# A change to a kernel

A Trainium2 kernel in raw Bass. Each change is traced through the code before it is run; then its result is given, and at the end why.

## The inputs

From the reference program:

~~~python
kernel_name = 'mk_gnn_resnorm_d4_gnn_r32_0c920b'
~~~

The reference program's inputs, by name, type and shape:

~~~text
x: float32 [50000, 128]
src: int32 [25000]
dst: int32 [25000]
edge_type_8: int32 [25000]
edge_weight: float32 [25000]
L0_gnn_p: float32 [128]
L0_gnn_w_ih: float32 [384, 128]
L0_gnn_w_hh: float32 [384, 128]
L0_gnn_b_ih: float32 [384]
L0_gnn_b_hh: float32 [384]
L0_gnn_W0: float32 [128, 128]
L1_gnn_W_pre: float32 [128, 256]
L1_gnn_b_pre: float32 [128]
L1_gnn_W_post: float32 [128, 1664]
L1_gnn_b_post: float32 [128]
L1_gnn_W_lin: float32 [128, 128]
L1_gnn_b_lin: float32 [128]
L2_gnn_Wq: float32 [128, 128]
L2_gnn_bq: float32 [128]
L2_gnn_Wk: float32 [128, 128]
L2_gnn_bk: float32 [128]
L2_gnn_Wv: float32 [128, 128]
L2_gnn_bv: float32 [128]
L2_gnn_Wo: float32 [128, 128]
L2_gnn_bo: float32 [128]
L2_gnn_edge_bias: float32 [8, 8]
L2_gnn_W1: float32 [128, 128]
L2_gnn_b1: float32 [128]
L2_gnn_W2: float32 [128, 128]
L2_gnn_b2: float32 [128]
L2_gnn_g1: float32 [128]
L2_gnn_be1: float32 [128]
L2_gnn_g2: float32 [128]
L2_gnn_be2: float32 [128]
L3_gnn_Wm: float32 [257, 128]
L3_gnn_bm: float32 [128]
L3_gnn_W1: float32 [256, 128]
L3_gnn_b1: float32 [128]
L3_gnn_W2: float32 [128, 128]
L3_gnn_b2: float32 [128]
~~~

## The kernel

This version passes the check below. Parts that the changes do not touch are left out, as marked.

~~~python
from contextlib import ExitStack
import concourse.bass as bass
from concourse import mybir
F32 = mybir.dt.float32
BF16 = mybir.dt.bfloat16
I32 = mybir.dt.int32
U32 = mybir.dt.uint32
ALU = mybir.AluOpType
ACT = mybir.ActivationFunctionType
AX = mybir.AxisListType.X
P = 128
TPG = 4
GROUP = P * TPG
TOP = 128
HEADS = 8
# ... lines 16 to 18 left out
ROOT = float(P) ** -0.5
# ... lines 20 to 40 left out
def tiles(ap):
    return ap.rearrange("p (t f) -> p t f", t=TPG)
# ... lines 43 to 46 left out
def wait(eng, sem, count):
    if not (isinstance(count, int) and count == 0):
        eng.wait_ge(sem, count)
# ... lines 50 to 74 left out
class Mem:
# ... lines 76 to 82 left out
    def sb(self, name, shape, dt=F32):
        return self.nc.alloc_sbuf_tensor(name, shape, dt)
    def ps(self, name):
        return self.nc.alloc_psum_tensor(name, [P, 512], F32)
    def sem(self, name):
        return self.nc.alloc_semaphore(name)
    def sems(self, name, n):
        return [self.sem(f"{name}{k}") for k in range(n)]
class Norm:
    def __init__(self, mem, name, S, per, squares=True, stats=False, by_scalar=False):
        self.per, self.mem = per, mem
# ... lines 94 to 100 left out
        self.var = [mem.sb(f"{name}_var{s}", [P, TPG]) for s in range(S)]
        self.rstd = [mem.sb(f"{name}_rstd{s}", [P, TPG]) for s in range(S)]
        self.summed = mem.sems(name + "_summed", S)
        self.rooted = mem.sems(name + "_rooted", S)
# ... lines 105 to 108 left out
        self.normed = mem.sems(name + "_normed", S)
# ... lines 110 to 114 left out
    def square(self, act, i, s, j, y):
        wait(act, self.summed[s], i * self.per + j)
        act.activation(self.sq[s][:, :, 0:P], y, ACT.Square, scale=ROOT).then_inc(self.squared[s], 1)
    def sums(self, dve, i, s, j):
        wait(dve, self.squared[s], self.nth(i, j))
        dve.tensor_reduce(self.var[s][:], self.sq[s][:], AX, ALU.add).then_inc(self.summed[s], 1)
    def moments(self, dve, i, s, y):
# ... lines 122 to 128 left out
        dve.tensor_scalar(self.var[s][:], self.mv[s][:, :, 1], EPS, None, ALU.add).then_inc(self.summed[s], 1)
    def root(self, pool, i, s, j, minus_half):
        wait(pool, self.summed[s], self.nth(i, j))
        pool.tensor_tensor(self.rstd[s][:], self.var[s][:], minus_half[:], ALU.pow).then_inc(self.rooted[s], 1)
    def root_by_scalar(self, act, i, s, j):
        wait(act, self.summed[s], self.nth(i, j))
        act.activation(self.rstd[s][:], self.var[s][:], ACT.Sqrt).then_inc(self.rooted[s], 1)
    def scale_by_scalar(self, act, i, s, j, out, y):
        wait(act, self.rooted[s], self.nth(i, j))
# ... lines 138 to 140 left out
        ins.then_inc(self.normed[s], 1)
    def wait_for_root(self, dve, i, s, j):
        wait(dve, self.rooted[s], self.nth(i, j))
# ... lines 144 to 153 left out
    def scale(self, dve, i, s, j, out, y):
        self.wait_for_root(dve, i, s, j)
        dve.tensor_tensor(tiles(out), tiles(y), over(self.rstd[s][:], P), ALU.mult).then_inc(self.normed[s], 1)
    def scale_moments(self, dve, i, s, j, out, y):
# ... lines 158 to 162 left out
        ins.then_inc(self.normed[s], 1)
def transpose_tiles(pe, out, rows, ident):
    for t in range(TPG):
        mm = pe.transpose(out[:, t:GROUP:TPG], rows[:, t * P:(t + 1) * P], ident[:])
    return mm
def rows_matmul(pe, out, cols, w, start=False, stop=False):
    for t in range(TPG):
        mm = pe.matmul(out[:, t * P:(t + 1) * P], cols[:, t:GROUP:TPG], w,
                       start=start, stop=stop, skip_group_check=True)
    return mm
def const_rows(pe, out, W, c):
    pe.matmul(out[:], W.ones3[:], W.const[:, c, :, :], start=True, stop=False, skip_group_check=True)
def groups_of(ap):
    return ap.rearrange("(g p t) f -> g p (t f)", p=P, t=TPG)
class Weights:
    def __init__(self, nc):
        mem = Mem(nc)
        square = lambda name: mem.sb("w_" + name, [P, P])
        self.ident = square("ident")
        self.heads = square("heads")
        self.ones = square("ones")
        self.pna_src = square("pna_src")
        self.pna_dense = square("pna_dense")
# ... lines 186 to 194 left out
        self.w1b = square("w1b")
        self.w2_msg = square("w2_msg")
        self.msg_src = square("msg_src")
        self.g2 = square("g2")
        self.be2 = square("be2")
        self.bo = square("bo")
# ... lines 201 to 206 stand in the diff
        self.msg_w = mem.sb("w_msg_w", [1, P])
        self.const = mem.sb("w_const", [3, C_ROWS, TPG, P], BF16)
        self.ones3 = mem.sb("w_ones3", [3, P], BF16)
        self.minus_half = mem.sb("w_minus_half", [P, TPG])
        self.cols = mem.sb("w_cols", [P, 16])
        self.b1_ffn = mem.sb("w_b1_ffn", [P, 1])
        self.b1_msg = mem.sb("w_b1_msg", [P, 1])
# ... lines 214 to 219 stand in the diff
    raw_post = mem.sb("f_post", [P, 13 * P])
    raw = {n: mem.sb("f_" + n, [P, P]) for n in ("linT", "pre", "w1", "w2", "wo", "w1b", "w2m", "wdT")}
    bias8 = mem.sb("f_bias8", [3 * TYPES, HEADS])
    bias_wide = mem.sb("f_bias_wide", [3 * TYPES, P])
    crow = mem.sb("f_crow", [1, C_ROWS * P])
    crow3 = mem.sb("f_crow3", [3, C_ROWS * P])
# ... lines 226 to 230 left out
    tmp = mem.sb("f_tmp", [P, P])
    bank = [mem.ps(f"f_bank{k}") for k in range(8)]
    loaded, made, step = mem.sem("f_loaded"), mem.sem("f_pool_made"), mem.sem("f_vector_step")
    linT_centred, block_made, block_copied = mem.sem("f_linT_centred"), mem.sem("f_block_made"), mem.sem("f_block_copied")
# ... lines 235 to 237 left out
    loads = [
# ... lines 239 to 241 left out
        (W.pna_src[:], A["L1_W_pre_srcT"]), (W.wq[:], A["L2_Wq"]),
# ... lines 243 to 245 left out
        (W.bo[:], A["L2_bo"].to_broadcast([P, P])), (W.cols[:, 0:10], A["columns"]),
    ] + [(rows[0:1, k, :], A["rows"][k:k + 1, :]) for k in range(5)]
    loads += [(bias8[k * TYPES:(k + 1) * TYPES, :], A["L2_edge_bias"]) for k in range(3)] + [(W.split[:], A["split"])]
    cols = W.cols
    with nc.Block() as block:
        @block.sync
        def _(sp):
            for out, src in loads:
                sp.dma_start(out, src).then_inc(loaded, 16)
        @block.gpsimd
        def _(pool):
            heads = W.heads[:].rearrange("p (h d) -> p h d", h=HEADS)
            depth = P // HEADS
            pool.memset(W.ident[:], 1.0).then_inc(made, 1)
            pool.memset(W.heads[:], float(depth) ** -0.5).then_inc(made, 1)
            pool.memset(W.minus_half[:], -0.5).then_inc(made, 1)
            pool.memset(W.ones[:], 1.0).then_inc(made, 1)
            pool.memset(W.ones3[:], 1.0).then_inc(made, 1)
            pool.wait_ge(made, 5)
            pool.affine_select(out=W.ident[:], in_=W.ident[:], compare_op=ALU.is_equal, fill=0.0,
                               base=0, pattern=[[1, P]], channel_multiplier=-1).then_inc(made, 1)
            pool.affine_select(out=heads, in_=heads, compare_op=ALU.is_ge, fill=0.0, base=0,
                               pattern=[[-depth, HEADS], [0, depth]], channel_multiplier=1).then_inc(made, 1)
            pool.wait_ge(made, 7)
            pool.affine_select(out=heads, in_=heads, compare_op=ALU.is_ge, fill=0.0, base=depth - 1,
                               pattern=[[depth, HEADS], [0, depth]], channel_multiplier=-1).then_inc(made, 1)
        @block.vector
        def _(dve):
            steps = [0]
            def then(ins):
                ins.then_inc(step, 1)
                steps[0] += 1
                dve.wait_ge(step, steps[0])
            def centre(out, src):
                mean = sums[0:src.shape[0], :]
                then(dve.tensor_reduce(mean, src, AX, ALU.add))
                then(dve.tensor_scalar(mean, mean, -1.0 / P, None, ALU.mult))
                then(dve.tensor_scalar(out, src, mean, None, ALU.add))
            def constant(c, r):
                then(dve.tensor_copy(crow[:, c * P:(c + 1) * P], r))
            def split(out, x, member):
                n, m = x.shape
                high, middle, low, sum_ = (part3[k][0:n, 0:m] for k in range(4))
# ... lines 289 to 292 left out
                then(dve.tensor_copy(low, x))
                then(dve.tensor_scalar(sum_, high, member[0], None, ALU.mult))
                then(dve.scalar_tensor_tensor(sum_, middle, member[1], sum_, ALU.mult, ALU.add))
                then(dve.scalar_tensor_tensor(sum_, low, member[2], sum_, ALU.mult, ALU.add))
# ... lines 297 to 299 left out
            dve.wait_ge(made, 8)
# ... lines 301 to 310 left out
            then(dve.tensor_scalar(W.g1c[:], W.ident[:], cols[:, G1:G1 + 1], None, ALU.mult))
            centre(W.g1c[:], W.g1c[:])
            then(dve.tensor_scalar(W.w1_ffn[:], raw["w1"][:], cols[:, G1:G1 + 1], None, ALU.mult))
            then(dve.tensor_tensor(row[:], rows[0:1, R_BE1, :], rows[0:1, R_B2_FFN, :], ALU.add))
            centre(row[:], row[:])
            constant(C_FFN, row[:])
            centre(row[:], rows[0:1, R_B2_MSG, :])
            constant(C_MSG, row[:])
            then(dve.tensor_copy(bias_wide[:].rearrange("p (h d) -> p h d", h=HEADS), over(bias8[:], P // HEADS)))
# ... lines 320 to 329 stand in the diff
                dve.wait_ge(own_made, k + 1)
                then(dve.tensor_copy(W.own[:, k, :], bank[4][:, 0:P]))
                then(dve.tensor_copy(row[:], bank[5][0:1, 0:P]))
                if k == 0:
                    centre(rows[0:1, R_B_LIN, :], rows[0:1, R_B_LIN, :])
                    then(dve.tensor_tensor(rows[0:1, R_B_LIN, :], rows[0:1, R_B_LIN, :], bank[5][0:1, P:2 * P], ALU.add))
# ... lines 336 to 346 stand in the diff
            constant(C_PNA_DENSE, row[:])
            dve.tensor_tensor(W.b1_ffn[:], cols[:, B1_FFN:B1_FFN + 1], bank[7][:, 0:1], ALU.add)
            dve.tensor_tensor(W.b1_msg[:], cols[:, B1_MSG:B1_MSG + 1], bank[7][:, 1:2], ALU.add)
            dve.tensor_tensor(W.w1a_edge[:], W.w1a[:], bank[7][:, P:2 * P], ALU.add).then_inc(rows_done, 1)
            dve.wait_ge(thrice_made, 1)
            then(dve.tensor_copy(crow3[:, 0:GROUP], bank[0][0:3, :]))
            then(dve.tensor_copy(crow3[:, GROUP:], bank[1][0:3, 0:C_ROWS * P - GROUP]))
            split(W.const[:], crow3[:], [W.ident[0:3, k:k + 1] for k in range(3)])
        @block.tensor
        def _(pe):
            pe.wait_ge(loaded, 16 * len(loads))
            pe.wait_ge(made, 8)
            pe.wait_ge(linT_centred, 1)
            for b in range(13):
                if b >= 4:
                    pe.wait_ge(block_copied, b - 3)
                pe.matmul(bank[b % 4][:, 0:P], raw_post[:, b * P:(b + 1) * P], raw["linT"][:],
                          start=True, stop=True).then_inc(block_made, 1)
            pe.matmul(bank[5][0:1, P:2 * P], cols[:, B_POST:B_POST + 1], raw["linT"][:], start=True, stop=True)
            for k in range(3):
                pe.wait_ge(csum_made, k + 1)
                pe.matmul(bank[5][0:1, 0:P], cols[:, B_PRE:B_PRE + 1], csum[:], start=True, stop=True)
                pe.matmul(bank[4][:, 0:P], raw["pre"][:], csum[:], start=True, stop=True).then_inc(own_made, 1)
            pe.wait_ge(std_made, 1)
            pe.matmul(bank[6][0:1, 0:P], W.ones[:, 0:1], tmp[:], start=True, stop=True)
            pe.matmul(bank[7][:, 0:1], raw["w1"][:], cols[:, BE1:BE1 + 1], start=True, stop=True)
            pe.matmul(bank[7][:, 1:2], raw["w1b"][:], cols[:, BM:BM + 1], start=True, stop=True)
# ... lines 374 to 377 left out
class EdgeData:
    def __init__(self, nc, plan):
        mem = Mem(nc)
        self.src0 = mem.sb("e_src0", [P, plan.LT], I32)
        self.src = mem.sb("e_src", [P, plan.LT], I32)
# ... lines 383 to 387 left out
        self.amp = mem.sb("e_amp", [P, plan.ET])
        self.att = mem.sb("e_att", [P, plan.ET])
    def add_low(self, nc, plan):
        self.low = Mem(nc).sb("e_low", [P, plan.EP], BF16)
    def add_keep(self, nc, plan):
        self.keep = Mem(nc).sb("e_keep", [P, plan.EP], BF16)
class OwnRows:
    def __init__(self, nc, plan):
        mem = Mem(nc)
        self.own = mem.sb("o_own", [P, plan.ET, 2])
        self.deg = mem.sb("o_deg", [P, plan.ET])
        self.half = mem.sb("o_half", [P, plan.ET])
    def root(self, mem, pool, Ed):
        rooted = mem.sem("o_rooted")
        pool.tensor_tensor(Ed.dinv[:], self.deg[:], self.half[:], ALU.pow).then_inc(rooted, 1)
        pool.wait_ge(rooted, 1)
        pool.tensor_copy(self.own[:, :, 1], Ed.dinv[:]).then_inc(rooted, 1)
        pool.wait_ge(rooted, 2)
    def scatter(self, mem, pool, D, Ed, plan, first, last):
        slot = [mem.sb(f"o_slot{u}_{first}", [P, TPG], I32) for u in range(2)]
        send = [mem.sb(f"o_send{u}_{first}", [P, TPG, 2]) for u in range(2)]
        slotted, moved = mem.sems(f"o_slotted_{first}_", 2), mem.sems(f"o_moved_{first}_", 2)
        def one_round(i):
            for u in range(2):
                at = bass.ds((i * 2 + u + first) * TPG, TPG)
                wait(pool, moved[u], i * 16 * TPG)
                pool.tensor_copy(slot[u][:], Ed.out[:, at]).then_inc(slotted[u], 1)
                pool.tensor_copy(send[u][:], self.own[:, at, :]).then_inc(slotted[u], 1)
# ... lines 416 to 428 left out
class Lookup:
    def __init__(self, mem, name, node, table, n):
        self.mem, self.node, self.table, self.n = mem, node, table, n
# ... lines 432 to 441 left out
    def take(self, pool, i, first, row, factor=None):
        at = bass.ds(first, self.n)
# ... lines 444 to 447 left out
def scan_rows(nc, A, D, W, plan):
    EG = plan.AG
    mem = Mem(nc)
    dst, prev = mem.sb("r_dst", [EG, GROUP], I32), mem.sb("r_prev", [EG, GROUP], I32)
    wt = mem.sb("r_wt", [EG, GROUP])
    keep, low = mem.sb("r_keep", [EG, GROUP], BF16), mem.sb("r_low", [EG, GROUP], BF16)
    ones, zeros = mem.sb("r_ones", [EG, GROUP]), mem.sb("r_zeros", [EG, GROUP])
    whole = mem.sb("r_whole", [EG, GROUP])
    part = [mem.sb(f"r_part{k}", [EG, GROUP]) for k in range(2)]
# ... lines 457 to 460 left out
    turned, back = mem.ps("r_turned"), mem.ps("r_back")
    loaded, step, stored = mem.sem("r_loaded"), mem.sem("r_vector_step"), mem.sem("r_stored")
    ends, lined, carried, entered, full = (mem.sem("r_" + n) for n in ("ends", "lined", "carried", "entered", "full"))
    with nc.Block() as block:
# ... lines 465 to 479 left out
            def then(ins):
                ins.then_inc(step, 1)
                steps[0] += 1
                dve.wait_ge(step, steps[0])
# ... lines 484 to 503 left out
        def _(pe):
            pe.wait_ge(ends, 1)
            last = slice(GROUP - 1, GROUP)
            for k, rows in enumerate((part[0], part[1], whole)):
                mm = pe.transpose(turned[0:1, k * P:k * P + EG], rows[:, last], W.ident[0:EG, 0:EG])
            mm.then_inc(lined, 1)
            pe.wait_ge(carried, 1)
            for k in range(2):
                mm = pe.matmul(back[0:EG, k:k + 1], carry[0:1, k, 0:EG], W.ones[0:1, 0:1], start=True, stop=True)
            mm.then_inc(entered, 1)
def edge_tables(nc, A, D, W, Ed, Own, plan):
    C, ET, EG = plan.C, plan.ET, plan.AG
    mem = Mem(nc)
    nxt = mem.sb("t_next", [P, ET], I32)
    dsti = mem.sb("t_dst", [P, ET], I32)
    cnt, end = mem.sb("t_cnt", [P, ET]), mem.sb("t_end", [P, ET])
    pos = mem.sb("t_pos", [P, ET], I32)
    base_i = mem.sb("t_base_i", [P, C], I32)
    base = mem.sb("t_base", [P, C, 2])
    loaded, step, stored = mem.sem("t_loaded"), mem.sem("t_vector_step"), mem.sem("t_stored")
    made, logged, tables = mem.sem("t_pool_made"), mem.sem("t_logged"), mem.sem("t_tables")
    NONE = float(1 << 22)
    LOADS = 7
    with nc.Block() as block:
        @block.sync
        def _(sp):
            tok = lambda ap: ap.rearrange("g (p t) -> p g t", t=TPG)
# ... lines 531 to 543 left out
            def then(ins):
                ins.then_inc(step, 1)
                steps[0] += 1
                dve.wait_ge(step, steps[0])
# ... lines 548 to 572 left out
def scores(nc, A, D, W, Ed, Own, plan, score):
    C, LAST = plan.C, plan.LAST
    mem = Mem(nc)
# ... lines 576 to 581 left out
    loaded, used = mem.sems("s_loaded", BUFS), mem.sem("s_used")
# ... lines 583 to 585 left out
    with nc.Block() as block:
        @block.sync
        def _(sp):
            sp.dma_start(pb[:], A["L0_p"].to_broadcast([P, P])).then_inc(p_loaded, 16)
            for n, (a, b, parts) in enumerate(chunks):
                if n >= BUFS:
                    sp.wait_ge(used, n - BUFS + 1)
                for lo, hi in pieces(parts):
                    src = bass.AP(tensor=A["x"].tensor, offset=(lo * C + a) * P,
# ... lines 595 to 613 left out
def top_nodes(nc, A, D, W, Ed, Own, plan, score, weight):
    C, LEVELS = plan.C, 3
    mem = Mem(nc)
# ... lines 617 to 635 left out
    step, loaded, made = mem.sem("k_step"), mem.sem("k_loaded"), mem.sem("k_made")
    best_found, best_stored, lists_loaded, val_loaded = (
        mem.sem("k_" + n) for n in ("best_found", "best_stored", "lists_loaded", "val_loaded"))
    found, rooted, tanhed = mem.sem("k_found"), mem.sem("k_rooted"), mem.sem("k_tanhed")
    normed, weighted, turned, copied, gates, opened, inner, newed = (
# ... lines 641 to 705 left out
            def then(ins):
                ins.then_inc(step, 1)
                steps[0] += 1
                dve.wait_ge(step, steps[0])
# ... lines 710 to 747 left out
class FeedForward:
    TURN, COPY, HIDDEN, GELU, PRODUCT, SQUARE, SUM, SCALE, JOIN, MOMENTS, LAST, STEPS = range(12)
    def __init__(self, mem, name, S, W, norm, j, last, jl, bank_wide, bank_rows, n, nT, h, y3, x, out):
        self.n, self.nT, self.h, self.y3, self.x, self.out = n, nT, h, y3, x, out
        self.S, self.W, self.norm, self.j, self.last, self.jl = S, W, norm, j, last, jl
        self.bw, self.br = bank_wide, bank_rows
        self.turned, self.copied, self.hidden, self.gelued, self.rows_made, self.joined, self.added = (
            mem.sems(name + "_" + n, S)
            for n in ("turned", "copied", "hidden", "gelued", "rows_made", "joined", "added"))
    def pe(self, pe, k, s, i):
        W = self.W
# ... lines 759 to 803 left out
def dense_pass(nc, A, D, W, Ed, plan):
    S, N, DG = plan.DS, plan.N, plan.DG
    mem = Mem(nc)
# ... lines 807 to 810 left out
    norm = Norm(mem, "dn", S, 5)
# ... lines 812 to 816 left out
    loaded, turned, copied, rows_made, residual, hidden, relued, st1, st2, st3, st4, biased = (sem[n] for n in names)
# ... lines 818 to 823 left out
    FF = SCALE2 + 1
    TURN3 = FF + ff.STEPS
    COPY3, HIDDEN, RELU, PRODUCT, RESIDUAL, SQUARE4, SUM4, SCALE4, STEPS = range(TURN3 + 1, TURN3 + 10)
    LAG = (0, 6, 17, 23)
    look = Lookup(mem, "dk", Ed.src0, D["node_row"], plan.LOOKUPS)
    look_at = [1 + q * (STEPS - 3) // plan.LOOKUPS for q in range(plan.LOOKUPS)]
    def part(ap, g):
        parts = P
        if isinstance(g, int) and g >= plan.NF:
            parts = max(0, (N - g * GROUP) // TPG)
        return bass.AP(tensor=ap.tensor, offset=g * GROUP * P, ap=[[TPG * P, parts], [1, TPG * P]]), parts
    with nc.Block() as block:
        @block.sync
        def _(sp):
            t1, t2, t3 = (groups_of(D[f"x{k}"]) for k in (1, 2, 3))
            def load(s, g):
                src, parts = part(A["x"], g)
                if parts == 0:
                    src, parts = part(A["x"], 0)
# ... lines 843 to 976 left out
        self.index, self.table, self.rows, self.mem = index, table, rows, mem
# ... lines 978 to 995 left out
def tok(ap, g):
    return over(ap[:, bass.ds(g * TPG, TPG)], P)
def pos(ap, g):
    return ap[:, bass.ds(g * GROUP, GROUP)]
def gcn_edges(nc, A, D, W, Ed, plan):
    S, rounds = plan.ES, plan.EG // plan.ES
    mem = Mem(nc)
    rows = lambda n: [mem.sb(f"g_{n}{s}", [P, GROUP]) for s in range(S)]
    src, own, x0, scaled, ownd, run, u, y, x1 = (rows(n) for n in ("src", "own", "x0", "scaled", "ownd", "run", "u", "y", "x1"))
    bank_src, bank_own, bank_out = ([mem.ps(f"g_{n}{s}") for s in range(S)] for n in ("bsrc", "bown", "bout"))
# ... lines 1006 to 1008 left out
    copied, weighted, turned, scanned, summed, made, mixed, masked, stored = (
# ... lines 1010 to 1012 left out
    WEIGH, TURN, SCAN, SUM, PRODUCT, OUTER, ADD, MOMENTS, SCALE, STEPS = range(10)
    AHEAD = TURN
    LAG = (0, 4)
    with nc.Block() as block:
        @block.gpsimd
        def _(pool):
# ... lines 1019 to 1021 left out
            def step(k, s, i):
                if another(i, rounds):
# ... lines 1024 to 1026 left out
                    if k == AHEAD + TPG:
                        wait(pool, copied[s], i + 1)
# ... lines 1029 to 1034 left out
        def _(act):
            def step(k, s, i):
                if k == WEIGH:
                    gown.arrived(act, i, s)
                    wait(act, mixed[s], 2 * i)
                    act.copy(x0[s][:], own[s][:]).then_inc(copied[s], 1)
# ... lines 1041 to 1044 left out
        def _(dve):
            dve.memset(run[S - 1][:], 0.0).then_inc(began, 1)
            dve.wait_ge(began, 1)
            def step(k, s, i):
                g = i * S + s
                if k == WEIGH:
                    gsrc.arrived(dve, i, s)
                    dve.tensor_tensor(tiles(scaled[s][:]), tiles(src[s][:]), tok(Ed.coef, g), ALU.mult).then_inc(weighted[s], 1)
                    gown.arrived(dve, i, s)
                    dve.tensor_tensor(tiles(ownd[s][:]), tiles(own[s][:]), tok(Ed.dinv, g), ALU.mult).then_inc(weighted[s], 1)
                if k == SCAN:
                    wait(dve, masked[s], 32 * i + 32)
                    wait(dve, turned[s], i + 1)
                    wait(dve, scanned[s - 1], i + 1 if s else i)
                    dve.tensor_tensor_scan(run[s][:], pos(Ed.keep, g), bank_src[s][:], run[s - 1][:, GROUP - 1:GROUP],
                                           ALU.mult, ALU.add).then_inc(scanned[s], 1)
                if k == SUM:
                    wait(dve, scanned[s], i + 1)
                    dve.tensor_tensor(u[s][:], run[s][:], bank_own[s][:], ALU.add).then_inc(summed[s], 1)
                if k == OUTER:
                    wait(dve, made[s], i + 1)
                    dve.tensor_tensor(tiles(y[s][:]), tiles(bank_out[s][:]), tok(Ed.dinv, g), ALU.mult).then_inc(mixed[s], 1)
                if k == ADD:
                    wait(dve, mixed[s], 2 * i + 1)
                    wait(dve, copied[s], i + 1)
                    dve.tensor_tensor(y[s][:], y[s][:], x0[s][:], ALU.add).then_inc(mixed[s], 1)
                if k == MOMENTS:
                    wait(dve, mixed[s], 2 * i + 2)
                    last.moments(dve, i, s, y[s])
                if k == SCALE:
                    wait(dve, stored[s], 16 * i)
                    last.scale_moments(dve, i, s, 0, x1[s], y[s])
            in_turns(dve, rounds, LAG, STEPS, step)
        @block.tensor
        def _(pe):
            def step(k, s, i):
                if k == TURN:
                    wait(pe, weighted[s], 2 * i + 2)
                    wait(pe, summed[s], i)
                    transpose_tiles(pe, bank_src[s], scaled[s], W.ident)
                    transpose_tiles(pe, bank_own[s], ownd[s], W.ident).then_inc(turned[s], 1)
                if k == PRODUCT:
                    wait(pe, summed[s], i + 1)
                    wait(pe, mixed[s], 2 * i)
                    rows_matmul(pe, bank_out[s], u[s], W.gru[:], start=True, stop=True).then_inc(made[s], 1)
            in_turns(pe, rounds, LAG, STEPS, step)
        @block.sync
        def _(sp):
            def step(k, s, i):
                g = i * S + s
                if k == WEIGH:
                    for mask, row in ((Ed.keep, D["keep"]), (Ed.low, D["low"])):
                        sp.dma_start(pos(mask, g), row[bass.ds(g, 1), :].to_broadcast([P, GROUP])).then_inc(masked[s], 16)
                if k == SCALE:
                    wait(sp, last.normed[s], i + 1)
                    sp.dma_start(table[g + plan.DG], x1[s][:]).then_inc(stored[s], 16)
            in_turns(sp, rounds, LAG, STEPS, step)
            if plan.AG > plan.EG:
                for g in range(plan.EG, plan.AG):
                    sp.dma_start(pos(Ed.low, g), D["low"][g:g + 1, :].to_broadcast([P, GROUP])).then_inc(padded, 16)
                sp.wait_ge(padded, 16 * (plan.AG - plan.EG))
            for s in range(S):
                sp.wait_ge(stored[s], 16 * rounds)
def pna_edges(nc, A, D, W, Ed, plan):
    S, rounds = plan.ES, plan.EG // plan.ES
    mem = Mem(nc)
    rows = lambda n: [mem.sb(f"p_{n}{s}", [P, GROUP]) for s in range(S)]
# ... lines 1112 to 1134 stand in the diff
            def load_own(s, i):
                sp.dma_start(own[s][:], tin[i * S + s + plan.DG]).then_inc(loaded[s], 16)
            def load_counts(s, i):
                sp.dma_start(rc[s][:], D["rcount"][bass.ds(i * S + s, 1), :].to_broadcast([P, GROUP])).then_inc(counted[s], 16)
            for s in range(S):
                load_own(s, 0)
                load_counts(s, 0)
            def step(k, s, i):
                if k == COPY and another(i, rounds):
                    wait(sp, turned[s], 2 * i + 2)
                    load_own(s, i + 1)
                if k == SUBTRACT and another(i, rounds):
                    wait(sp, averaged[s], 2 * i + 2)
                    load_counts(s, i + 1)
                if k == SCALE:
                    wait(sp, norm.normed[s], i + 1)
                    sp.dma_start(tout[i * S + s + plan.DG], x2[s][:]).then_inc(stored[s], 16)
            in_turns(sp, rounds, LAG, STEPS, step, tail=1)
            for s in range(S):
                sp.wait_ge(stored[s], 16 * rounds)
        @block.gpsimd
        def _(pool):
            if plan.AG > plan.EG:
                pool.memset(Ed.dst[:, plan.EG * TPG:], 0)
# ... lines 1159 to 1164 stand in the diff
                        gsrc.begin(pool, i + 1, s, (i + 1) * S + s)
                    gsrc.tile(pool, s, AHEAD.index(k))
                if k in LOOK:
                    if k == LOOK[0]:
                        look[s].begin(pool, i, (i * S + s) * TPG, 2)
                    look[s].fetch(pool, LOOK.index(k))
                if k == SUM:
                    norm.root(pool, i, s, 0, W.minus_half)
                    look[s].take(pool, i, (i * S + s) * TPG, Ed.dst)
# ... lines 1174 to 1229 stand in the diff
        def _(dve):
            norm.set_eps(dve, began)
            for k, rows_ in enumerate((mx, mn, s1, s2)):
                dve.memset(rows_[S - 1][:], 0.0).then_inc(began, 1)
            dve.wait_ge(began, S + 4)
            end = slice(GROUP - 1, GROUP)
            def step(k, s, i):
# ... lines 1237 to 1250 stand in the diff
                    dve.tensor_tensor(var[s][:], s2[s][:], rc[s][:], ALU.mult).then_inc(averaged[s], 1)
                if k == SUBTRACT:
                    wait(dve, averaged[s], 2 * i + 2)
                    wait(dve, m2_made[s], i + 1)
                    dve.tensor_tensor(var[s][:], var[s][:], m2[s][:], ALU.subtract).then_inc(var_made[s], 1)
# ... lines 1256 to 1275 stand in the diff
def attention_edges(nc, A, D, W, Ed, plan):
    S, rounds = plan.AS, plan.A_ROUNDS
    mem = Mem(nc)
    rows = lambda n: [mem.sb(f"a_{n}{s}", [P, GROUP]) for s in range(S)]
    src, own, srcT, ownT, q, qk = (rows(n) for n in ("src", "own", "srcT", "ownT", "q", "qk"))
    fade, prob, pv, den, acc, x2b = (rows(n) for n in ("fade", "prob", "pv", "den", "acc", "x2b"))
# ... lines 1282 to 1285 left out
    v = srcT
    wide, sums = [mem.ps(f"a_wide{s}") for s in range(S)], [mem.ps(f"a_sums{s}") for s in range(S)]
    norm = Norm(mem, "an", S, 2)
    last = Norm(Mem(nc), "al", S, 1, squares=False, stats=True)
    ff = FeedForward(mem, "af", S, W, norm, 0, last, 0, wide, sums,
                     n=prob, nT=srcT, h=ownT, y3=fade, x=x2b, out=x3)
    gsrc = Gather(mem, "as", S, Ed.src, D["x2"], src)
    gown = Gather(mem, "ao", S, Ed.dst, D["x2"], own)
    (turned, copied, q_made, q_moved, k_made, v_made, v_moved, matched, hot_made, logits, peaked, differed, exped, valued,
     scanned, divided, out_made, residual, loaded, stored) = (mem.sems("a_" + n, S) for n in (
        "turned", "copied", "q_made", "q_moved", "k_made", "v_made", "v_moved", "matched", "hot_made", "logits", "peaked", "differed",
        "exped", "valued", "scanned", "divided", "out_made", "residual", "loaded", "stored"))
    wide_inv, widened = qk, mem.sems("a_widened", S)
    den_turned, inverted, spread = mem.sems("a_den_turned", S), mem.sems("a_inverted", S), mem.sems("a_spread", S)
# ... lines 1300 to 1302 left out
    BQc, BKc, BVc = (W.cols[:, k:k + 1] for k in (BQ, BK, BV))
    (TURN, COPY, PROJECT, MOVE, MATCH, LOGITS, PEAK, DIFFER, FADE, EXP, ACCUMULATE, VALUES, INVERT, WIDEN, SPREAD,
     DIVIDE, PRODUCT, RESIDUAL, SQUARE, SUM, SCALE, FF) = range(22)
    STEPS = FF + ff.STEPS
    AHEAD_SRC, AHEAD_OWN = range(PROJECT, PROJECT + 3 * TPG, 3), range(SPREAD + 1, SPREAD + 1 + 3 * TPG, 3)
    LAG = (0, 8, 14)
    with nc.Block() as block:
        @block.sync
        def _(sp):
            def load(s, i):
                sp.dma_start(typ[s][:], A["type_row"][bass.ds(i * S + s, 1), :].to_broadcast([3 * TYPES, GROUP])).then_inc(loaded[s], 16)
            for s in range(S):
                load(s, 0)
            def step(k, s, i):
# ... lines 1317 to 1319 left out
                if k == FF + ff.LAST:
                    wait(sp, last.normed[s], i + 1)
                    sp.dma_start(tout[i * S + s + plan.DG], x3[s][:]).then_inc(stored[s], 16)
            in_turns(sp, rounds, LAG, STEPS, step, tail=1)
            for s in range(S):
                sp.wait_ge(stored[s], 16 * rounds)
        @block.gpsimd
        def _(pool):
# ... lines 1328 to 1330 left out
            def step(k, s, i):
# ... lines 1332 to 1338 left out
                if k == COPY:
                    gown.arrived(pool, i, s)
                    wait(pool, ff.joined[s], i)
                    pool.tensor_tensor(tiles(x2b[s][:]), tiles(own[s][:]), each(W.be2[:], TPG), ALU.add).then_inc(ff.added[s], 1)
# ... lines 1343 to 1347 left out
        def _(pe):
            def step(k, s, i):
                if k == TURN:
                    gsrc.arrived(pe, i, s)
                    wait(pe, norm.normed[s], 2 * i)
                    transpose_tiles(pe, wide[s], src[s], W.ident).then_inc(turned[s], 1)
                    gown.arrived(pe, i, s)
                    transpose_tiles(pe, sums[s], own[s], W.ident).then_inc(turned[s], 1)
                if k == PROJECT:
                    wait(pe, copied[s], 2 * i + 2)
                    pe.matmul(sums[s][:], W.wq[:], ownT[s][:], start=True, stop=True).then_inc(q_made[s], 1)
# ... lines 1359 to 1367 left out
                if k == VALUES:
                    wait(pe, scanned[s], 2 * i + 1)
                    for t in range(TPG):
                        mm = pe.matmul(wide[s][:, t * HEADS:(t + 1) * HEADS], den[s][:, t:GROUP:TPG], W.ident[:, 0:P:P // HEADS],
                                       start=True, stop=True)
                    mm.then_inc(den_turned[s], 1)
                if k == SPREAD:
                    wait(pe, widened[s], i + 1)
                    for t in range(TPG):
                        mm = pe.transpose(wide[s][:, t:GROUP:TPG], wide_inv[s][:, t * P:(t + 1) * P], W.ident[:])
# ... lines 1378 to 1412 left out
        def _(dve):
# ... lines 1414 to 1418 left out
            end = slice(GROUP - 1, GROUP)
# ... lines 1420 to 1472 left out
def message_edges(nc, A, D, W, Ed, plan):
    S, rounds = plan.ES, plan.EG // plan.ES
    mem = Mem(nc)
    rows = lambda n: [mem.sb(f"m_{n}{s}", [P, GROUP]) for s in range(S)]
    src, own, srcT, ownT, mx, h, y, x4 = (rows(n) for n in ("src", "own", "srcT", "ownT", "mx", "h", "y", "x4"))
    wrow = [mem.sb(f"m_wrow{s}", [1, GROUP]) for s in range(S)]
    oslot = [mem.sb(f"m_oslot{s}", [P, TPG], I32) for s in range(S)]
    bank = [[mem.ps(f"m_b{s}{k}") for k in range(4)] for s in range(S)]
    norm = Norm(mem, "mn", S, 1, by_scalar=True)
    gsrc = Gather(mem, "mg", S, Ed.src, D["x3"], src)
    turned, copied, made, scanned, hidden, relued, out_made, residual, loaded, oslotted, stored = (
# ... lines 1484 to 1487 left out
    TURN, COPY, SOURCE, OWN, HIDDEN, RELU, PRODUCT, RESIDUAL, SQUARE, SUM, SCALE, SCATTER = range(12)
    STEPS = SCATTER + TPG
    AHEAD = range(COPY, COPY + 2 * TPG, 2)
    LAG = (0, 7)
# ... lines 1492 to 1593 left out
def build(nc, A, out, nodes, edges):
    plan = Plan(nodes, edges)
    EG, AG, R = plan.EG, plan.AG, plan.R
# ... lines 1597 to 1607 left out
    W = Weights(nc)
    with nc.cleanup_on_exit():
        fold_weights(nc, A, W)
    Ed = EdgeData(nc, plan)
# ... lines 1612 to 1614 left out
        mem = Mem(nc)
# ... lines 1616 to 1675 left out
def kernel(**inputs):
# ... lines 1677 to 1682 left out
    for name, v in arrays.items():
        fed["in_" + name] = v
        A[name] = nc.dram_tensor("in_" + name, v.shape, mybir.dt.from_np(v.dtype), kind="ExternalInput").ap()
# ... lines 1686 to 1689 left out
~~~

## The check

Each version is built for the chip and then run in the instruction-level simulator with its race detector on. The run must end, and the outputs must be finite and agree with the reference within bounds. A version can fail by a data race, a semaphore race, a deadlock, NaN or inf, wrong values, a read of memory that it has not written, or a refusal by the build. The simulator fills memory that was never written with NaN and refuses most reads of bytes that still belong to an earlier tile.

## Change 1, to the kernel above

~~~diff
--- before.py
+++ after.py
@@ -201,6 +201,7 @@
         self.gru = square("gru")
         self.gru_dense = square("gru_dense")
         self.post = mem.sb("w_post", [P, 13, P])
+        self.post_x = self.post[:, X_BLOCK, :]
         self.own = mem.sb("w_own", [P, 3, P])
         self.head_bias = mem.sb("w_head_bias", [3 * TYPES, P], BF16)
         self.split = mem.sb("w_split", [3 * TYPES, 4])
@@ -214,6 +215,11 @@
 G1, BE1, B1_FFN, BQ, BK, BV, B1_MSG, BM, B_POST, B_PRE = range(10)
 C_FFN, C_MSG, C_WO, C_PNA_DENSE, C_PNA = range(5)
 C_ROWS = C_PNA + 3
+STATS, SCALERS = 4, 3
+MX, MN, MEAN, STD = range(STATS)
+X_BLOCK = STATS * SCALERS
+def stat_block(n, k):
+    return n * SCALERS + k
 R_BE1, R_B2_FFN, R_B2_MSG, R_B_LIN, R_BO, R_MADE = range(6)
 def fold_weights(nc, A, W):
     mem = Mem(nc)
@@ -320,10 +326,11 @@
             split(W.head_bias[:], bias_wide[:], [W.split[:, k + 1:k + 2] for k in range(3)])
             for b in range(13):
                 dve.wait_ge(block_made, b + 1)
-                dve.tensor_copy(W.post[:, b, :], bank[b % 4][:, 0:P]).then_inc(block_copied, 1)
+                to = X_BLOCK if b == 0 else stat_block((b - 1) % STATS, (b - 1) // STATS)
+                dve.tensor_copy(W.post[:, to, :], bank[b % 4][:, 0:P]).then_inc(block_copied, 1)
             dve.wait_ge(block_copied, 13)
             for k in range(3):
-                mx, mn, mean = (W.post[:, 1 + 4 * k + n, :] for n in range(3))
+                mx, mn, mean = (W.post[:, stat_block(n, k), :] for n in (MX, MN, MEAN))
                 then(dve.tensor_tensor(csum[:], mx, mn, ALU.add))
                 dve.tensor_tensor(csum[:], csum[:], mean, ALU.add).then_inc(csum_made, 1)
                 then(dve.tensor_scalar(mn, mn, -1.0, None, ALU.mult))
@@ -336,11 +343,11 @@
                     then(dve.tensor_tensor(row[:], row[:], rows[0:1, R_B_LIN, :], ALU.add))
                 constant(C_PNA + k, row[:])
             then(dve.tensor_scalar(tmp[:], W.ident[:], -1.0 / P, None, ALU.add))
-            then(dve.tensor_tensor(W.pna_dense[:], W.post[:, 0, :], tmp[:], ALU.add))
+            then(dve.tensor_tensor(W.pna_dense[:], W.post_x, tmp[:], ALU.add))
             then(dve.tensor_tensor(W.own[:, 0, :], W.own[:, 0, :], W.pna_dense[:], ALU.add))
             ln2 = 0.6931471805599453
-            then(dve.scalar_tensor_tensor(tmp[:], W.post[:, 8, :], ln2, W.post[:, 4, :], ALU.mult, ALU.add))
-            then(dve.scalar_tensor_tensor(tmp[:], W.post[:, 12, :], 1.0 / ln2, tmp[:], ALU.mult, ALU.add))
+            then(dve.scalar_tensor_tensor(tmp[:], W.post[:, stat_block(STD, 1), :], ln2, W.post[:, stat_block(STD, 0), :], ALU.mult, ALU.add))
+            then(dve.scalar_tensor_tensor(tmp[:], W.post[:, stat_block(STD, 2), :], 1.0 / ln2, tmp[:], ALU.mult, ALU.add))
             dve.tensor_scalar(tmp[:], tmp[:], EPS ** 0.5, None, ALU.mult).then_inc(std_made, 1)
             dve.wait_ge(last_made, 1)
             then(dve.tensor_tensor(row[:], rows[0:1, R_B_LIN, :], bank[6][0:1, 0:P], ALU.add))
@@ -1112,23 +1119,31 @@
     src, own, srcT, ownT, neg, sqr, rc = (rows(n) for n in ("src", "own", "srcT", "ownT", "neg", "sqr", "rc"))
     mx, mn, s1, s2, mean, var = (rows(n) for n in ("mx", "mn", "s1", "s2", "mean", "var"))
     y, x2 = (rows(n) for n in ("y", "x2"))
-    m2, std, ya = sqr, var, neg
-    bank = [[mem.ps(f"p_b{s}{k}") for k in range(4)] for s in range(S)]
+    m2, std = sqr, var
+    amp, att = ([mem.sb(f"p_{n}{s}", [P, TPG]) for s in range(S)] for n in ("amp", "att"))
+    bank_src, bank_own = ([mem.ps(f"p_{n}{s}") for s in range(S)] for n in ("bsrc", "bown"))
+    bank_out = [mem.ps(f"p_bout{t}") for t in range(TPG)]
+    part = lambda t, k: bank_out[t][:, k * P:(k + 1) * P]
     norm = Norm(mem, "pn", S, 1)
     gsrc = Gather(mem, "pg", S, Ed.src, D["x1"], src)
     look = [Lookup(mem, f"pk{s}", Ed.dst0, D["node_row"], TPG) for s in range(S)]
-    (turned, copied, made, negated, squared, scanned, averaged, m2_made, var_made, rooted, mixed,
+    (turned, copied, made, negated, squared, scanned, averaged, m2_made, var_made, rooted, scalers,
      loaded, stored) = (mem.sems("p_" + n, S) for n in (
         "turned", "copied", "made", "negated", "squared", "scanned", "averaged", "m2_made", "var_made", "rooted",
-        "mixed", "loaded", "stored"))
-    sums_made, counted = mem.sems("p_sums_made", S), mem.sems("p_counted", S)
+        "scalers", "loaded", "stored"))
+    tile_made, plain, amped, mixed = (mem.sems("p_" + n, S) for n in ("tile_made", "plain", "amped", "mixed"))
+    counted = mem.sems("p_counted", S)
     began = mem.sem("p_began")
     tin, tout = groups_of(D["x1"]), groups_of(D["x2"])
-    TURN = 0
-    (COPY, SOURCE, OWN, SCAN, MEAN, EXTREMES, SUBTRACT, CLAMP, ROOT, DEVIATION, SCALERS, ADD, ADD2, SQUARE, SUM,
-     SCALE, STEPS) = range(TURN + 1, TURN + 18)
-    AHEAD, LOOK = (COPY, SOURCE, SCAN, EXTREMES), (OWN, MEAN, SUBTRACT, CLAMP)
-    LAG = (0, 6)
+    TURN, COPY, SOURCE, SCAN, MEAN_, SUBTRACT, CLAMP, ROOT = range(8)
+    PRODUCT = 12
+    PRODUCTS = (PRODUCT, PRODUCT + 2, PRODUCT + 3, PRODUCT + 4)
+    MIX = (PRODUCT + 1, PRODUCT + 3, PRODUCT + 5, PRODUCT + 6)
+    SQUARE, SUM, SCALE, STEPS = range(PRODUCT + 7, PRODUCT + 11)
+    STEPS = 2 * (PRODUCT - 1)
+    AHEAD, LOOK = (COPY, SOURCE, SCAN, MEAN_), (SUBTRACT, CLAMP, ROOT, ROOT + 1)
+    LAG = (0, PRODUCT - 1)
+    assert SCALE < STEPS
     with nc.Block() as block:
         @block.sync
         def _(sp):
@@ -1159,6 +1174,11 @@
             for s in range(S):
                 gsrc.fetch(pool, 0, s, s)
             def step(k, s, i):
+                if k == TURN:
+                    at = bass.ds((i * S + s) * TPG, TPG)
+                    wait(pool, mixed[s], TPG * i)
+                    pool.tensor_copy(amp[s][:], Ed.amp[:, at]).then_inc(scalers[s], 1)
+                    pool.tensor_copy(att[s][:], Ed.att[:, at]).then_inc(scalers[s], 1)
                 if k in AHEAD and another(i, rounds):
                     if k == AHEAD[0]:
                         wait(pool, turned[s], 2 * i + 1)
@@ -1174,56 +1194,63 @@
             in_turns(pool, rounds, LAG, STEPS, step, tail=1)
         @block.tensor
         def _(pe):
-            def products(s, n, cols, stop=False):
-                for k in range(3):
-                    mm = rows_matmul(pe, bank[s][1 + k], cols[s], W.post[:, 1 + 4 * k + n, :], stop=stop)
-                return mm
+            def products(s, i, t):
+                out = bank_out[t][:, 0:SCALERS * P]
+                at = slice(t, GROUP, TPG)
+                if s:
+                    wait(pe, mixed[0], TPG * i + t + 1)
+                elif not (isinstance(i, int) and i == 0):
+                    pe.wait_ge(mixed[S - 1], TPG * i - TPG + t + 1)
+                pe.matmul(out, W.ones3[:], W.const[:, C_PNA:C_PNA + SCALERS, 0, :], start=True, stop=False, skip_group_check=True)
+                pe.matmul(out, ownT[s][:, at], W.own[:], start=False, stop=False, skip_group_check=True)
+                for n, cols in ((MX, mx), (MN, mn), (MEAN, mean), (STD, std)):
+                    mm = pe.matmul(out, cols[s][:, at], W.post[:, stat_block(n, 0):stat_block(n, SCALERS), :],
+                                   start=False, stop=n == STD, skip_group_check=True)
+                mm.then_inc(tile_made[s], 1)
             def step(k, s, i):
                 if k == TURN:
                     gsrc.arrived(pe, i, s)
-                    wait(pe, mixed[s], 4 * i)
-                    transpose_tiles(pe, bank[s][0], src[s], W.ident).then_inc(turned[s], 1)
+                    wait(pe, scanned[s], 4 * i)
+                    transpose_tiles(pe, bank_src[s], src[s], W.ident).then_inc(turned[s], 1)
                     wait(pe, loaded[s], 16 * i + 16)
-                    transpose_tiles(pe, bank[s][1], own[s], W.ident).then_inc(turned[s], 1)
+                    transpose_tiles(pe, bank_own[s], own[s], W.ident).then_inc(turned[s], 1)
                 if k == SOURCE:
                     wait(pe, copied[s], 2 * i + 1)
-                    pe.matmul(bank[s][0][:], W.pna_src[:], srcT[s][:], start=True, stop=True).then_inc(made[s], 1)
-                if k == OWN:
-                    wait(pe, copied[s], 2 * i + 2)
-                    for b in range(3):
-                        const_rows(pe, bank[s][1 + b], W, C_PNA + b)
-                        rows_matmul(pe, bank[s][1 + b], ownT[s], W.own[:, b, :])
-                if k == EXTREMES:
-                    wait(pe, scanned[s], 4 * i + 4)
-                    products(s, 0, mx)
-                    products(s, 1, mn)
-                if k == SUBTRACT:
-                    wait(pe, averaged[s], 2 * i + 1)
-                    products(s, 2, mean)
-                if k == DEVIATION:
-                    wait(pe, rooted[s], i + 1)
-                    products(s, 3, std, stop=True).then_inc(sums_made[s], 1)
+                    pe.matmul(bank_src[s][:], W.pna_src[:], srcT[s][:], start=True, stop=True).then_inc(made[s], 1)
+                if k in PRODUCTS:
+                    if k == PRODUCT:
+                        wait(pe, copied[s], 2 * i + 2)
+                        wait(pe, scanned[s], 4 * i + 4)
+                        wait(pe, averaged[s], 2 * i + 1)
+                        wait(pe, rooted[s], i + 1)
+                    products(s, i, PRODUCTS.index(k))
             in_turns(pe, rounds, LAG, STEPS, step)
         @block.scalar
         def _(act):
             def step(k, s, i):
                 if k == COPY:
                     wait(act, turned[s], 2 * i + 1)
-                    act.copy(srcT[s][:], bank[s][0][:]).then_inc(copied[s], 1)
+                    act.copy(srcT[s][:], bank_src[s][:]).then_inc(copied[s], 1)
                     wait(act, turned[s], 2 * i + 2)
-                    act.copy(ownT[s][:], bank[s][1][:]).then_inc(copied[s], 1)
-                if k == OWN:
+                    act.copy(ownT[s][:], bank_own[s][:]).then_inc(copied[s], 1)
+                if k == SCAN:
                     wait(act, made[s], i + 1)
-                    act.activation(sqr[s][:], bank[s][0][:], ACT.Square).then_inc(squared[s], 1)
-                    act.activation(neg[s][:], bank[s][0][:], ACT.Copy, scale=-1.0).then_inc(negated[s], 1)
-                if k == EXTREMES:
+                    act.activation(sqr[s][:], bank_src[s][:], ACT.Square).then_inc(squared[s], 1)
+                    act.activation(neg[s][:], bank_src[s][:], ACT.Copy, scale=-1.0).then_inc(negated[s], 1)
+                if k == MEAN_:
                     wait(act, averaged[s], 2 * i + 1)
                     act.activation(m2[s][:], mean[s][:], ACT.Square).then_inc(m2_made[s], 1)
                 if k == ROOT:
                     wait(act, var_made[s], 2 * i + 2)
                     act.activation(std[s][:], var[s][:], ACT.Sqrt).then_inc(rooted[s], 1)
+                if k in MIX:
+                    t = MIX.index(k)
+                    if t == 0:
+                        wait(act, norm.normed[s], i)
+                    wait(act, tile_made[s], TPG * i + t + 1)
+                    act.copy(y[s][:, t * P:(t + 1) * P], part(t, 0)).then_inc(plain[s], 1)
                 if k == SQUARE:
-                    wait(act, mixed[s], 4 * i + 4)
+                    wait(act, mixed[s], TPG * i + TPG)
                     norm.square(act, i, s, 0, tiles(y[s][:]))
             in_turns(act, rounds, LAG, STEPS, step)
         @block.vector
@@ -1237,14 +1264,15 @@
                 g = i * S + s
                 if k == SCAN:
                     wait(dve, made[s], i + 1)
+                    wait(dve, scanned[s - 1], 4 * (i + 1 if s else i))
+                    wait(dve, tile_made[s], TPG * i)
+                    dve.tensor_tensor_scan(s1[s][:], pos(Ed.keep, g), bank_src[s][:], s1[s - 1][:, end], ALU.mult, ALU.add).then_inc(scanned[s], 1)
+                    dve.tensor_tensor_scan(mx[s][:], pos(Ed.low, g), bank_src[s][:], mx[s - 1][:, end], ALU.add, ALU.max).then_inc(scanned[s], 1)
                     wait(dve, squared[s], i + 1)
+                    dve.tensor_tensor_scan(s2[s][:], pos(Ed.keep, g), sqr[s][:], s2[s - 1][:, end], ALU.mult, ALU.add).then_inc(scanned[s], 1)
                     wait(dve, negated[s], i + 1)
-                    wait(dve, scanned[s - 1], 4 * (i + 1 if s else i))
-                    dve.tensor_tensor_scan(s1[s][:], pos(Ed.keep, g), bank[s][0][:], s1[s - 1][:, end], ALU.mult, ALU.add).then_inc(scanned[s], 1)
-                    dve.tensor_tensor_scan(mx[s][:], pos(Ed.low, g), bank[s][0][:], mx[s - 1][:, end], ALU.add, ALU.max).then_inc(scanned[s], 1)
-                    dve.tensor_tensor_scan(s2[s][:], pos(Ed.keep, g), sqr[s][:], s2[s - 1][:, end], ALU.mult, ALU.add).then_inc(scanned[s], 1)
                     dve.tensor_tensor_scan(mn[s][:], pos(Ed.low, g), neg[s][:], mn[s - 1][:, end], ALU.add, ALU.max).then_inc(scanned[s], 1)
-                if k == MEAN:
+                if k == MEAN_:
                     wait(dve, counted[s], 16 * i + 16)
                     wait(dve, scanned[s], 4 * i + 4)
                     dve.tensor_tensor(mean[s][:], s1[s][:], rc[s][:], ALU.mult).then_inc(averaged[s], 1)
@@ -1256,20 +1284,19 @@
                 if k == CLAMP:
                     wait(dve, var_made[s], 2 * i + 1)
                     dve.tensor_scalar(var[s][:], var[s][:], 0.0, EPS, ALU.max, ALU.add).then_inc(var_made[s], 1)
-                if k == SCALERS:
-                    wait(dve, sums_made[s], i + 1)
-                    dve.tensor_tensor(tiles(ya[s][:]), tiles(bank[s][2][:]), tok(Ed.amp, g), ALU.mult).then_inc(mixed[s], 1)
-                    dve.tensor_tensor(tiles(y[s][:]), tiles(bank[s][3][:]), tok(Ed.att, g), ALU.mult).then_inc(mixed[s], 1)
-                if k == ADD:
-                    wait(dve, mixed[s], 4 * i + 2)
-                    dve.tensor_tensor(ya[s][:], ya[s][:], bank[s][1][:], ALU.add).then_inc(mixed[s], 1)
-                if k == ADD2:
-                    wait(dve, mixed[s], 4 * i + 3)
-                    dve.tensor_tensor(y[s][:], y[s][:], ya[s][:], ALU.add).then_inc(mixed[s], 1)
+                if k in MIX:
+                    t = MIX.index(k)
+                    c = slice(t * P, (t + 1) * P)
+                    if t == 0:
+                        wait(dve, scalers[s], 2 * i + 2)
+                    wait(dve, plain[s], TPG * i + t + 1)
+                    dve.scalar_tensor_tensor(y[s][:, c], part(t, 1), amp[s][:, t:t + 1], y[s][:, c], ALU.mult, ALU.add).then_inc(amped[s], 1)
+                    wait(dve, amped[s], TPG * i + t + 1)
+                    dve.scalar_tensor_tensor(y[s][:, c], part(t, 2), att[s][:, t:t + 1], y[s][:, c], ALU.mult, ALU.add).then_inc(mixed[s], 1)
                 if k == SUM:
                     norm.sums(dve, i, s, 0)
                 if k == SCALE:
-                    wait(dve, mixed[s], 4 * i + 4)
+                    wait(dve, mixed[s], TPG * i + TPG)
                     wait(dve, stored[s], 16 * i)
                     norm.scale(dve, i, s, 0, x2[s][:], y[s][:])
             in_turns(dve, rounds, LAG, STEPS, step)
~~~

### Trace

1. Hunks in order.
- `Weights`: view `post_x` of `w_post` block 12.
- Constants `STATS`, `SCALERS`, `MX..STD`, `X_BLOCK`, `stat_block`.
- Three `fold_weights` hunks: blocks of `W.post` are written and read at new indices.
- `pna_edges` header: `amp`, `att` [128,4]; PSUM `bank_src`, `bank_own` per stream, four shared `bank_out`; semaphores `scalers`, `tile_made`, `plain`, `amped`; new steps, `LAG = (0, 11)`.
- Pool: two copies at TURN.
- PE: `products` per tile; TURN waits on `scanned`. ACT: square and negate move to SCAN; copy at MIX.
- DVE: SCAN waits reordered, plus `tile_made`.
- DVE: MIX replaces SCALERS/ADD/ADD2.

2. Permutation. Old block b = 1+4k+n goes to 3n+k: b=1→0, b=5→1, b=4→9, b=8→10, b=12→11, b=0→12. The std reads are 10, 9, 11, that is old 8, 4, 12. All 13 blocks are written before `wait_ge(block_copied, 13)`. `MEAN` stays the module constant 2; the local step is `MEAN_`. Indices agree.

3. Steps and space. `range(8)` has 8 names, `range(19, 23)` 4. PRODUCTS = 12,14,15,16; MIX = 13,15,17,18; SQUARE 19, SUM 20, SCALE 21, STEPS 22. `LAG` has two entries, so S=2 and PSUM takes 2+2+4 = 8 banks, the whole of it. `in_turns` is left out; the lag is read as stream 1 running step k at stream 0's step k+11.

4. Matmul operands. `out` is 384 fp32 columns, within one bank. The constant matmul has bf16 `ones3` [3,128] and bf16 `W.const[:, 4:7, 0, :]`, 3×128 columns; `C_ROWS` = 7 keeps it in range. `W.own[:]` is [128,3,128]; the `post` slices are 0:3, 3:6, 6:9, 9:12, with `stat_block(STD, 3)` = 12 exclusive. `start=True` opens each group, and a bank holds one group at a time. Part k is then const k + own k + the four statistics under scaler k, as old bank 1+k.

5. Mix. y = part0, then part1·amp + y, then part2·att + y: the old sum. Each DVE instruction has one PSUM tensor input, and `amp`/`att` are SBUF pointer scalars at partition 0. Row p of tile t is column t of `amp[s]`, as in `tok`. Can ACT and DVE meet in `bank_out[t]`? `wait(dve, plain[s], TPG * i + t + 1)` follows the copy's completion; `amped` orders the two DVE updates.

6. Sharing of `bank_out`. Stream 0, i=0: no wait. Stream 1, i=0, t=0: `mixed[0] >= 1`, given at stream 0's MIX 13. Stream 0, i=1, t=3: `mixed[1] >= 4`, given at stream 1's step 18 = time 29, needed at time 22+16 = 38. Last round: the same pattern, `4i-4+t+1`. `mixed` follows `plain`, so the ACT read is covered too. All producers lie earlier in time; no cycle.

7. `amp`/`att`. Pool waits `mixed[s] >= 4i` before overwriting; DVE waits `scalers >= 2i+2` at t=0 and is held there for later tiles. Both increments are needed. The writer of `Ed.amp` is left out; the old code read the same slice.

8. `y[s]`. ACT's first copy waits `norm.normed[s] >= i`, the previous `scale`. ACT's previous square is covered through `squared`→`sums`→`rooted`→`scale`. SQUARE waits `mixed >= 4i+4`. Closed by those two waits.

9. TURN with `mixed` removed. `wait(pe, scanned[s], 4 * i)` covers both DVE scans of `bank_src`, and, through `squared` and `negated` waited before the s2 and mn scans, both ACT reads. `bank_own[s]` was read by ACT's copy, which PE waited for at PRODUCT (`copied >= 2i+2`). `srcT` is overwritten after `turned >= 2i+1`; that transpose comes behind PE's wait on `scanned`, which follows `made`. `ownT` is overwritten after `turned >= 2i+2`; the Trainium skill, "PSUM — Partial Sum Buffer", states that matmuls complete in program order, so the products of round i-1 are finished.

10. Statistic tiles. `mx`, `mn` are overwritten after `wait(dve, tile_made[s], TPG * i)`; `mean` and `var` later on DVE, behind that wait. `sqr[s]` at round i: its readers of round i-1 were the s2 scan and SUBTRACT; `made >= i+1` follows PE's PRODUCT wait on `rooted >= i`, which follows `var_made`. `neg[s]` is covered by `scanned >= 4i`. The carry read `s1[s-1][:, end]` against the overwrite is covered by `wait(dve, scanned[s - 1], ...)`. These hold.

11. SCAN on `bank_src[s]`. Who reads the bank after the SOURCE matmul, and what separates them?
- ACT: `wait(act, made[s], i + 1)`, then `act.activation(sqr[s][:], bank_src[s][:], ACT.Square)` and `act.activation(neg[s][:], bank_src[s][:], ACT.Copy, scale=-1.0)`.
- DVE: `wait(dve, made[s], i + 1)`, `scanned[s - 1]`, `tile_made`, then `tensor_tensor_scan(s1[s][:], ..., bank_src[s][:], ...)` and the `mx` scan of the same bank.
- `wait(dve, squared[s], i + 1)` now stands after those two scans, `wait(dve, negated[s], i + 1)` later still. Before the change both preceded all four scans, so ACT had left the bank before DVE entered.

First trip, i=0, s=0: the `scanned[-1]` count is 0 and the `tile_made` count is 0, so `wait` emits neither. Both engines are released by `made[0] = 1` alone and read all 128 partitions × 512 columns of `p_bsrc0`. For s=1, i=0: DVE also needs `scanned[0] >= 4`, long met; the same release by `made[1]`. In a middle and the last round, `tile_made >= 4i` and `scanned` say nothing of ACT's reads in round i. ACT waits on nothing from DVE there either. The Trainium skill, "PSUM — Partial Sum Buffer", states that two engines on one bank and quadrant at once raise a collision, a ScalarE read against a VectorE read included, and that the colliding reads return wrong data. The two readers are unordered on every trip: a PSUM bank conflict.

12. Remaining places. Sync's `load_counts` at SUBTRACT and `load_own` at COPY keep their counts: `averaged` and `turned` still rise by 2 a round. AHEAD and LOOK each keep four steps, 1–4 and 5–8, all below STEPS and before `take` at SUM 20. `Lookup` and `Gather` bodies are left out. SUBTRACT's `m2_made` now comes from step MEAN_ = 4, ahead of step 5.

13. Weighing. Layout, operands, counts and write hazards close. One fault stays open: ScalarE and VectorE read `bank_src[s]` with no order between them, from round 0, stream 0, independent of schedule. Both accesses are reads, so the finding rests on the bank rule, not on a write hazard. The expected first failure is a PSUM bank conflict at the first SCAN.

Verdict before the run: it fails with a data race (chance of passing: 25 in 100).

### Result

The version failed with a data race.

~~~text
PsumBankConflict: PSUM bank conflict (core 0): Activation READ(p_bsrc0) and the earlier DVE READ(p_bsrc0) both use PSUM bank 0, partitions 0-31, and nothing orders them: the earlier instruction is DVE instruction #4128 and engine Activation is only synchronized with DVE instructions through #4120.
Prior Instruction I-5759 : DVE TensorScalarPtr out=[dt.float32@p_mx0_set:[[512, 128], [1, 512]]] in=[dt.bfloat16@e_low_set:[[26112, 128], [1, 512]], dt.float32@p_mx1_set+511:[[512, 128], [1, 1]], dt.float32@p_bsrc0_set:[[512, 128], [1, 512]]] op0=AluOpType.add reverse0=False op1=AluOpType.max reverse1=False apply_transpose=False is_tensor_scalar_addr=False is_scalar_tensor_tensor=True is_tensor_tensor_scan=True negate_second_output=False  update:S[p_scanned0]++1
Current Instruction I-5582 : ACT Activation wait:S[p_made0]>=1 out=[dt.float32@p_sqr0_set:[[512, 128], [1, 512]]] in=[dt.float32@p_bsrc0_set:[[512, 128], [1, 512]], 0, 1, 0] func=ActivationFunctionType.Square  update:S[p_squared0]++1
~~~

## Trying a fix

Step 11 found this fault. Instruction #4128 is DVE's `mx` scan of `p_bsrc0`; the current one is ACT's Square, released by `p_made0` >= 1. Activation knows DVE only through #4120. The fix waits for both `squared` and `negated` before the first scan.

~~~diff
--- before.py
+++ after.py
@@ -1267,9 +1267,9 @@
                     wait(dve, scanned[s - 1], 4 * (i + 1 if s else i))
                     wait(dve, tile_made[s], TPG * i)
+                    wait(dve, squared[s], i + 1)
+                    wait(dve, negated[s], i + 1)
                     dve.tensor_tensor_scan(s1[s][:], pos(Ed.keep, g), bank_src[s][:], s1[s - 1][:, end], ALU.mult, ALU.add).then_inc(scanned[s], 1)
                     dve.tensor_tensor_scan(mx[s][:], pos(Ed.low, g), bank_src[s][:], mx[s - 1][:, end], ALU.add, ALU.max).then_inc(scanned[s], 1)
-                    wait(dve, squared[s], i + 1)
                     dve.tensor_tensor_scan(s2[s][:], pos(Ed.keep, g), sqr[s][:], s2[s - 1][:, end], ALU.mult, ALU.add).then_inc(scanned[s], 1)
-                    wait(dve, negated[s], i + 1)
                     dve.tensor_tensor_scan(mn[s][:], pos(Ed.low, g), neg[s][:], mn[s - 1][:, end], ALU.add, ALU.max).then_inc(scanned[s], 1)
                 if k == MEAN_:
~~~

Both ACT reads of `bank_src[s]` now complete before either DVE scan of it, in every round. ACT enters the bank again only after a later `made`, which follows PE's wait on `scanned`. Counts and memory are unchanged, and ACT's two instructions wait only for `made`, so no cycle appears. `bank_out` is already ordered by `plain` and `mixed`. The remaining risk is a second fault in the new mix or in left-out helper bodies that the early stop hid. Chance of passing: 88 in 100.

The patched version passed the check.

The run confirms that both waits ahead of the first scan cure the fault in the simulator (not run on a chip). They give up the overlap of the `s1` and `mx` scans with ACT's two reads. In the printed order the first scan reads the bank, so the fix puts both waits before it. The `s2` and `mn` scans read no PSUM, so they could also stand first, each behind its own wait, with the `s1` and `mx` scans after both waits. "Only after a later `made`" is false: ACT's COPY reads the bank on `turned`, itself behind PE's `scanned` wait.

## Why change 1 failed

The deciding rule comes from the Trainium skill, "PSUM — Partial Sum Buffer": two engines must not access one bank and 32-partition quadrant at once, reads against reads included. In the earlier kernel the `squared` and `negated` waits stood above all four scans. By that page a chip is harmed too: an overlap raises `PSUM_COLLISION` and colliding reads return wrong data (not run on a chip).

The trace in hindsight. Step 11 decided it, and holds. One count is false: step 1 names three `fold_weights` hunks, but the diff has two, at old lines 320 and 336, and nothing later rests on that count. Step 3 guessed the meaning of `LAG` because `in_turns` is left out, and the times 29 and 38 in step 6 rest on that guess; steps 7 and 12 rested on the left-out writer of `Ed.amp` and the `Lookup` and `Gather` bodies. The patched version keeps all those lines and passed, so the simulator found no fault in them. The first result also settles step 13's reservation: the checker reports two reads of one bank.

To carry over. When waits are moved later to start work sooner, list every engine's accesses to each PSUM bank, and check that semaphores order every two accesses that come from different engines and share a 32-partition quadrant of it. A ScalarE read and a VectorE read released by the same semaphore can collide although neither writes.
